# A change to a kernel

A Trainium2 kernel in raw Bass for eight cores. Each change is traced through the code before it is run; then its result is given, and at the end why.

## The inputs

From the reference program:

~~~python
kernel_name = 'mk_prb_d1_jaxref_1024_f42a8c'
def setup_inputs(seed: int = 0):
    np.random.seed(seed)
    _w = jnp.asarray
    def _L0_attn_setup():
        import jax, jax.numpy as jnp
        import numpy as np
        B, T = (4, 2048)
        D_MODEL = 1024
        N_HEADS = 8
        HEAD_DIM = 256
        KV_LRANK = 64
        def _orthogonalize_per_head(w):
            chunks = w.reshape(N_HEADS, HEAD_DIM, D_MODEL)
            def ns(m):
                A = m @ m.T
                Bm = 1.5 * jnp.eye(HEAD_DIM, dtype=m.dtype) - 0.5 * A
                return Bm @ m
            return jax.vmap(ns)(chunks).reshape(w.shape)
        key = jax.random.key(seed)
        ks = jax.random.split(key, 6)
        def lin(k, out_dim, in_dim):
            bound = 1.0 / np.sqrt(in_dim)
            return jax.random.uniform(k, (out_dim, in_dim), jnp.float32, -bound, bound)
        Wq = _orthogonalize_per_head(lin(ks[0], N_HEADS * HEAD_DIM, D_MODEL))
        return {'x': jax.random.normal(ks[1], (B, T, D_MODEL), jnp.float32), 'Wq': Wq, 'Wkv_down': lin(ks[2], KV_LRANK, D_MODEL), 'Wk_up': lin(ks[3], N_HEADS * HEAD_DIM, KV_LRANK), 'Wv_up': lin(ks[4], N_HEADS * HEAD_DIM, KV_LRANK), 'Wo': lin(ks[5], D_MODEL, N_HEADS * HEAD_DIM)}
    _L0_attn_in = _L0_attn_setup()
    def _L0_ffn_setup():
        import jax, jax.numpy as jnp
        import numpy as np
        HIDDEN = 1024
        INNER = 4096
        def _weight_quant(w):
            scale = 1.0 / jnp.clip(jnp.mean(jnp.abs(w)), 1e-05)
            wq = jnp.clip(jnp.round(w * scale), -1.0, 1.0) / scale
            return w + jax.lax.stop_gradient(wq - w)
        def _act_quant(x):
            scale = 127.0 / jnp.clip(jnp.max(jnp.abs(x), axis=-1, keepdims=True), 1e-05)
            xq = jnp.clip(jnp.round(x * scale), -128.0, 127.0) / scale
            return x + jax.lax.stop_gradient(xq - x)
        def _bitlinear(x, w):
            return jnp.einsum('bsi,oi->bso', _act_quant(x), _weight_quant(w))
        key = jax.random.key(seed)
        k0, k1, k2, k3 = jax.random.split(key, 4)
        x = jax.random.normal(k0, (4, 2048, HIDDEN), dtype=jnp.float32)
        w_gate = jax.random.normal(k1, (INNER, HIDDEN), dtype=jnp.float32) / np.sqrt(HIDDEN)
        w_up = jax.random.normal(k2, (INNER, HIDDEN), dtype=jnp.float32) / np.sqrt(HIDDEN)
        w_down = jax.random.normal(k3, (HIDDEN, INNER), dtype=jnp.float32) / np.sqrt(INNER)
        return {'x': x, 'w_gate': w_gate, 'w_up': w_up, 'w_down': w_down}
    _L0_ffn_in = _L0_ffn_setup()
    _d = {
        "L0_attn_x": _L0_attn_in["x"],
        "L0_attn_Wq": _L0_attn_in["Wq"],
        "L0_attn_Wkv_down": _L0_attn_in["Wkv_down"],
        "L0_attn_Wk_up": _L0_attn_in["Wk_up"],
        "L0_attn_Wv_up": _L0_attn_in["Wv_up"],
        "L0_attn_Wo": _L0_attn_in["Wo"],
        "L0_ffn_w_gate": _L0_ffn_in["w_gate"],
        "L0_ffn_w_up": _L0_ffn_in["w_up"],
        "L0_ffn_w_down": _L0_ffn_in["w_down"],
    }
    _x0 = _d["L0_attn_x"]
    _d["L0_attn_x"] = jax.random.normal(jax.random.fold_in(jax.random.key(seed), 1), (8, 4096, 1024), dtype=_x0.dtype)
    del _x0
    return _d
~~~

## The kernel

This version passes the check below. Parts that the changes do not touch are left out, as marked.

~~~python
import numpy as np
import ml_dtypes
import contextlib
import concourse.bass as bass
import concourse.mybir as mybir
from concourse.bass_utils import run_bass_kernel_spmd
F32 = mybir.dt.float32
BF16 = mybir.dt.bfloat16
AF = mybir.ActivationFunctionType
ALU = mybir.AluOpType
AX = mybir.AxisListType
T = 4096
D = 1024
NH = 8
DO = 2048
LR = 64
NI = 4096
NTC = T // 128
NDC = D // 128
NW = 96
CM = 12582912.0
ISCL = 0.0625
class Tally:
    def __init__(self, sem, known):
        self.sem = sem
        self.n = 0
        self.seen = {}
        self.known = known
    def up(self, name, by=1):
        self.n += by
        self.seen[name] = self.n
        return self.sem, by
    def at(self, name):
        return self.sem, 1 if self.known is None else self.known[name]
PRO = NTC + 10
def lat_iter(ts):
    return max(4 * ts + 6, 10 + ts)
def pro_plan():
    plan = [(tc + 3, 0, ("xq", tc)) for tc in range(NTC)]
    plan += [(tc + 1, 1, ("xn", tc)) for tc in range(NTC)]
    plan += [(h + 1, 2, ("w", h)) for h in range(NH)]
    plan += [(lat_iter(ts), 3, ("lat", ts)) for ts in range(8)]
    plan += [(lat_iter(ts) + 2, 4, ("ln", ts)) for ts in range(8)]
    plan += [(14 + 2 * r + g, 5, ("wo", r, g)) for r in range(8) for g in range(2)]
    plan += [(17 + 2 * r, 6, ("m", r)) for r in range(8)]
    by_iter = [[e for ti, _, e in sorted(plan) if ti == it] for it in range(PRO)]
    return by_iter
P2_LAG = 64 + 12
POS = 64 * 32 + P2_LAG + 40
def w_at(j):
    return 64 * (j // 3) + (10, 34, 50)[j % 3]
W_AT = {w_at(j): j for j in range(NW)}
def pv_units(g):
    found = []
    for hu in (g // 32 - 1, g // 32):
        if 0 <= hu < 64:
            found += [(hu, kt) for kt in range(32) if 32 * hu + 5 + (kt * 29) // 32 == g]
    return found
def build(known):
    nc = bass.Bass("TRN2", target_bir_lowering=False, detect_race_conditions=False)
    def dram_in(name, shape, dt=F32):
        return nc.dram_tensor(name, shape, dt, kind="ExternalInput").ap()
# ... lines 63 to 72 left out
    y_d = nc.dram_tensor("y", [T, D], F32, kind="ExternalOutput").ap()
    def dram(name, shape):
        return nc.dram_tensor(name, shape, BF16, kind="Internal").ap()
# ... lines 76 to 82 left out
    with contextlib.ExitStack() as ctx:
        def sbuf(n, s, dt):
            return ctx.enter_context(nc.sbuf_tensor(n, s, dt))
        def sig(name):
            t = Tally(ctx.enter_context(nc.semaphore("s_" + name)),
                      None if known is None else known[name])
            tallies[name] = t
            return t
        def sigs(name, n):
            return [sig(f"{name}{i}") for i in range(n)]
        arA = sbuf("arA", [128, 32768], BF16)
        arB = sbuf("arB", [128, 38912], BF16)
# ... lines 95 to 102 left out
        psF = ctx.enter_context(nc.psum_tensor("psF", [128, 4096], F32))
        def bank(i, n=1):
            return psF[:, i * 512:(i + n) * 512]
        def tbank(i):
            return bank(i).bitcast(BF16)
# ... lines 108 to 112 left out
        abs_acc = smf[:, 160:256]
        bvec = smf[:, 256:260]
        scw = smf[:, 260:263]
        epsv = smf[:, 264:265]
        mu11 = smf[:, 265:266]
# ... lines 118 to 125 left out
        def xnT(dc, t0, n):
            return arA[:, dc * T + t0: dc * T + t0 + n]
        hqt = [arA[:, b * 4096:(b + 1) * 4096] for b in (0, 1)]
        uto = [arA[:, 8192 + b * 512: 8192 + (b + 1) * 512] for b in (0, 1)]
        def qe(qb, p, half):
            o = (qb % 2) * 4096 + half * 2048 + p * 512
            return arB[:, o:o + 512]
        latE = [arB[:, 8192 + 4096 * half: 12288 + 4096 * half] for half in (0, 1)]
        latV = [arB[:, 16384 + 4096 * half: 20480 + 4096 * half].rearrange("pp (k r) -> pp k r", r=128)
                for half in (0, 1)]
        wpT = arB[:, 24576:28672]
        pT = [arB[:, 28672 + b * 512: 29184 + b * 512] for b in range(8)]
        wqs = [arB[:, 28672 + b * 2048: 30720 + b * 2048] for b in (0, 1)]
        wot = [arB[:, 32768 + b * 2048: 34816 + b * 2048] for b in (0, 1)]
        won = arB[:, 36864:38912]
        xqt = [arB[:, 32768 + b * 1024: 33792 + b * 1024] for b in (0, 1)]
        hq = arB[:, 34816:38912]
        xst = [arC[:, b * 1024:(b + 1) * 1024] for b in range(3)]
        xn32 = [arC[:, 3072 + b * 1024: 4096 + b * 1024] for b in (0, 1)]
        wsa = [arC[:, 5120 + b * 1024: 6144 + b * 1024] for b in range(3)]
        xqs = [arC[:, 8192 + b * 512: 8704 + b * 512].bitcast(BF16) for b in (0, 1)]
        wsb = [arC[:, b * 1024:(b + 1) * 1024] for b in range(3)]
        rden = arC[:, 3072:3584]
        h32 = [arC[:, b * 4096:(b + 1) * 4096] for b in (0, 1)]
        sil = [arC[:, 8192 + b * 512: 8704 + b * 512] for b in range(4)]
        x4 = [arC[:, b * 1024:(b + 1) * 1024] for b in (0, 1)]
        out32 = [arC[:, 2048 + b * 1024: 3072 + b * 1024] for b in (0, 1)]
        wku = sw[:, 0:1024]
        wvu = sw[:, 1024:2048]
        wkv2T = sw[:, 2048:3072]
        wkvn = sw[0:LR, 3072:4096]
        wlo = [sw[:, b * 1024:(b + 1) * 1024] for b in (0, 1)]
        ub = [sw[:, 2048 + b * 512: 2560 + b * 512] for b in (0, 1)]
        xnb = [p1b[:, b * 1024:(b + 1) * 1024] for b in (0, 1)]
        xq = [p1b[:, 2048 + b * 1024: 3072 + b * 1024] for b in (0, 1)]
        wtr = [p1b[:, b * 1024:(b + 1) * 1024] for b in (0, 1)]
        wts = [p1b[:, 2048 + b * 1024: 3072 + b * 1024] for b in (0, 1)]
        d_id, d_wkv, d_up = sig("id"), sig("wkv"), sig("up")
        d_wq, d_won = sigs("wq", 2), sig("won")
        d_x, d_xq, d_wa = sigs("x", 3), sigs("xq", 2), sigs("wa", 3)
        d_u, d_wb, d_ws = sigs("u", 2), sigs("wb", 3), sigs("ws", 2)
        d_wg, d_wu, d_wd = sigs("wg", 8), sigs("wu", 8), sigs("wd", 8)
        d_xqt, d_hs, d_hqt, d_ut = sigs("xqt", 2), sig("hs"), sigs("hqt", 2), sigs("ut", 2)
        d_x4, d_y = sigs("x4", 2), sigs("y", 2)
        p_tr, p_w, p_lat, p_q, p_m = sig("p_tr"), sig("p_w"), sig("p_lat"), sig("p_q"), sig("p_m")
        p_mean, p_s1, p_s2, p_pv, p_misc = sig("p_mean"), sig("p_s1"), sig("p_s2"), sig("p_pv"), sig("p_misc")
        p_gate, p_up, p_down, p_wo = sig("p_gate"), sig("p_up"), sig("p_down"), sig("p_wo")
        v_own, v_nrm, v_xq, v_tr, v_m = sig("v_own"), sig("v_nrm"), sig("v_xq"), sig("v_tr"), sig("v_m")
        v_max, v_negm, v_u, v_tern = sig("v_max"), sig("v_negm"), sig("v_u"), sig("v_tern")
        v_mul, v_hs, v_hq, v_y = sig("v_mul"), sig("v_hs"), sig("v_hq"), sig("v_y")
        a_sd, a_xnb, a_tq, a_abs, a_tr = sig("a_sd"), sig("a_xnb"), sig("a_tq"), sig("a_abs"), sig("a_tr")
        a_w, a_lat, a_q, a_exp, a_misc = sig("a_w"), sig("a_lat"), sig("a_q"), sig("a_exp"), sig("a_misc")
        a_sil, a_th, a_ht = sig("a_sil"), sig("a_th"), sig("a_ht")
        by_iter = pro_plan()
        uses = [(v_tr, ("wkv",))]
        for it in range(PRO):
            for e in by_iter[it]:
                if e[0] in ("xn", "ln"):
                    uses.append((v_tr, e))
                elif e[0] in ("xq", "wo"):
                    uses.append((a_tr, e))
        use_of = {e: u for u, (_, e) in enumerate(uses)}
        def tb_of(e):
            return 4 + use_of[e] % 4
        pass_w = []
        for slot, (src, cols, dst) in enumerate(((wg_d, D, wgT_d), (wu_d, D, wuT_d), (wd_d, NI, wdT_d))):
            for i in range(32):
                r, cb = divmod(i, cols // 1024)
                pass_w.append((src[r * 128:(r + 1) * 128, cb * 1024:(cb + 1) * 1024],
                               dst.rearrange("(c pp) o -> pp c o", pp=128)[:, cb * 8:(cb + 1) * 8, r * 128:(r + 1) * 128],
                               slot))
        misc_at = {}
        for n in range(2, 32):
            misc_at.setdefault(64 * (n - 2) + 20, []).append(("q", n))
        for n in range(32):
            misc_at.setdefault(64 * (n + 1) + 3, []).append(("bias", n))
        for j in range(NW):
            misc_at.setdefault(w_at(j), []).append(("w", j))
        misc = [e for g in sorted(misc_at) for e in misc_at[g]]
        misc_before = {e: misc[i - 1] if i else None for i, e in enumerate(misc)}
        def sync_program(sp):
            sp.dma_start(out=ident[:], in_=id_d).then_inc(*d_id.up(0, 16))
            def x_load(tc):
                if tc >= 3:
                    sp.wait_ge(*v_nrm.at(("xn32", tc - 3)))
                    sp.wait_ge(*a_xnb.at(tc - 3))
                sp.dma_start(out=xst[tc % 3][:, :], in_=x_d[tc * 128:(tc + 1) * 128, :]).then_inc(
                    *d_x[tc % 3].up(tc, 16))
            def xq_store(tc):
                sp.wait_ge(*a_tr.at(("xq", tc)))
                sp.dma_start(out=xqT_d.rearrange("(c pp) t -> pp c t", pp=128)[:, :, tc * 128:(tc + 1) * 128],
                             in_=xqs[tc % 2].rearrange("pp (c t) -> pp c t", t=128)).then_inc(*d_xq[tc % 2].up(tc, 16))
            for tc in range(3):
# ... lines 219 to 224 left out
            for tc in range(NTC - 3, NTC):
                xq_store(tc)
            sp.wait_ge(*p_misc.at(("q", 31)))
            sp.wait_ge(*d_ws[0].at(30))
            sp.wait_ge(*d_ws[1].at(31))
# ... lines 230 to 233 left out
            def xqt_load(tc):
                if tc >= 2:
                    sp.wait_ge(*p_up.at((tc - 2, 7)))
                sp.dma_start(out=xqt[tc % 2].rearrange("pp (c t) -> pp c t", t=128),
                             in_=xqT_d.rearrange("(c pp) t -> pp c t", pp=128)[:, :, tc * 128:(tc + 1) * 128]).then_inc(
                    *d_xqt[tc % 2].up(tc, 16))
            def hq_store(tc):
                sp.wait_ge(*a_ht.at((tc, 3)))
                sp.dma_start(out=hqT_d.rearrange("(c pp) t -> pp c t", pp=128)[:, :, tc * 128:(tc + 1) * 128],
                             in_=p1b.rearrange("pp (c t) -> pp c t", t=128)).then_inc(*d_hs.up(tc, 16))
            sp.wait_ge(*d_xq[0].at(NTC - 2))
            sp.wait_ge(*d_xq[1].at(NTC - 1))
            sp.wait_ge(*p_m.at(7))
            xqt_load(0)
            xqt_load(1)
# ... lines 249 to 260 left out
            def hqt_load(tc):
                if tc >= 2:
                    sp.wait_ge(*p_down.at(tc - 2))
                sp.dma_start(out=hqt[tc % 2].rearrange("pp (c t) -> pp c t", t=128),
                             in_=hqT_d.rearrange("(c pp) t -> pp c t", pp=128)[:, :, tc * 128:(tc + 1) * 128]).then_inc(
                    *d_hqt[tc % 2].up(tc, 16))
# ... lines 267 to 282 left out
        def tensor_program(pe):
            def bank_wait(e):
                u = use_of[e]
                if u >= 4:
                    own, name = uses[u - 4]
                    pe.wait_ge(*own.at(name))
# ... lines 289 to 293 left out
            def turned(e):
# ... lines 295 to 301 left out
                elif e[0] == "wo":
                    src, n = won[:, e[2] * 1024:(e[2] + 1) * 1024], 8
                    pe.wait_ge(*d_won.at(e[1]))
                else:
                    pe.wait_ge(*a_lat.at(e[1]))
                    for i in range(4):
# ... lines 308 to 315 left out
            def absorbed(h):
                pe.wait_ge(*d_wq[h % 2].at(h))
                if h == 0:
                    pe.wait_ge(*d_up.at("v"))
                else:
                    pe.wait_ge(*a_w.at(h - 1))
                for dc in range(NDC):
                    for oc in range(2):
                        m = pe.matmul(bank(0)[:, dc * LR:(dc + 1) * LR],
                                      wqs[h % 2][:, oc * 1024 + dc * 128: oc * 1024 + (dc + 1) * 128],
                                      wku[:, (2 * h + oc) * LR:(2 * h + oc + 1) * LR], start=(oc == 0), stop=(oc == 1))
                m.then_inc(*p_w.up(h))
            def latents(ts):
                pe.wait_ge(*v_tr.at(("xn", 4 * ts + 3)))
                if ts >= 1:
                    pe.wait_ge(*a_lat.at(ts - 1))
                for dc in range(NDC):
                    m = pe.matmul(bank(1), wkv2T[:, dc * 128:(dc + 1) * 128], xnT(dc, ts * 512, 512),
                                  start=(dc == 0), stop=(dc == NDC - 1))
                m.then_inc(*p_lat.up(ts))
            def queries(n, b):
                qb, p = divmod(n, 4)
                for dc in range(NDC):
                    m = pe.matmul(bank(b), wpT[:, dc * 512 + p * 128: dc * 512 + (p + 1) * 128],
                                  xnT(dc, qb * 512, 512), start=(dc == 0), stop=(dc == NDC - 1))
                return m
            def outs(r):
                pe.wait_ge(*a_tr.at(("wo", r, 1)))
                if r == 0:
                    pe.wait_ge(*a_w.at(NH - 1))
                else:
                    pe.wait_ge(*v_m.at(r - 1))
                for h in range(NH):
                    hi, j = divmod(h, 4)
                    for oc in range(2):
                        m = pe.matmul(bank(0)[hi * LR:(hi + 1) * LR, j * 128:(j + 1) * 128],
                                      wvu[:, (2 * h + oc) * LR:(2 * h + oc + 1) * LR],
                                      wot[r % 2][:, (2 * h + oc) * 128:(2 * h + oc + 1) * 128],
                                      start=(oc == 0), stop=(oc == 1))
                m.then_inc(*p_m.up(r))
            for it in range(PRO):
                for e in by_iter[it]:
                    if e[0] == "w":
                        absorbed(e[1])
                    elif e[0] == "lat":
                        latents(e[1])
                    elif e[0] == "m":
                        outs(e[1])
                    else:
                        turned(e)
            pe.wait_ge(*v_tr.at(("xn", 3)))
            pe.wait_ge(*a_w.at(NH - 1))
            for n in range(2):
                queries(n, 2 + n).then_inc(*p_q.up(n))
            pe.wait_ge(*a_lat.at(7))
            for s in range(3):
                pe.wait_ge(*v_own.at(("wsum", s)))
                pe.matmul(bank(1)[0:1, 0:1], ones_t[:, 0:1], wsum, start=True, stop=True).then_inc(
                    *p_mean.up((s, 0)))
                pe.wait_ge(*v_own.at(("mu", s)))
                pe.matmul(bank(1)[:, 0:1], ones_t[0:1, :], mu11[0:1, :], start=True, stop=True).then_inc(
                    *p_mean.up((s, 1)))
            def shared(e):
                before = misc_before[e]
                if before is not None:
                    pe.wait_ge(*a_misc.at(before))
                if e[0] == "q":
                    m = queries(e[1], 7)
                elif e[0] == "bias":
                    n = e[1]
                    pe.wait_ge(*v_negm.at(n))
                    for j in range(4):
                        for half in range(2):
                            r = LR * (1 - half)
                            o = (n % 2) * 8 + j * 2 + half
                            m = pe.matmul(bank(7)[r:r + 1, j * 128:(j + 1) * 128], negm[:, o:o + 1], ident[:],
                                          start=True, stop=True)
                else:
                    j = e[1]
                    pe.wait_ge(*v_tern.at(j))
                    for i in range(8):
                        m = pe.transpose(tbank(7)[:, i * 128:(i + 1) * 128], wtr[j % 2][:, i * 128:(i + 1) * 128], ident[:])
                m.then_inc(*p_misc.up(e))
            for own, name in uses[-4:]:
                pe.wait_ge(*own.at(name))
            pe.wait_ge(*v_m.at(7))
            pe.wait_ge(*v_own.at(("bvec", 2)))
            pe.wait_ge(*a_q.at(1))
            pe.wait_ge(*v_own.at("zero"))
            for g in range(POS):
                g2 = g - P2_LAG
                if 0 <= g2 < 2048:
                    hu, kt = divmod(g2, 32)
                    n, half = divmod(hu, 2)
                    qb, p = divmod(n, 4)
                    if g2 >= 2:
                        pe.wait_ge(*a_exp.at(g2 - 2))
                    if kt == 0 and half == 0:
                        pe.wait_ge(*a_misc.at(("bias", n)))
                    rows = 128 if half else LR + 1
                    pe.matmul(bank(4 + g2 % 2), latE[half][0:rows, kt * 128:(kt + 1) * 128], qe(qb, p, half)[0:rows, :],
                              start=True, stop=True).then_inc(*p_s2.up(g2))
                if g % 2 == 0 and g < 2048:
                    k1 = g // 2
                    n, i = divmod(k1, 32)
                    j, c = divmod(i, 8)
                    qb, p = divmod(n, 4)
                    b = (k1 % 2) * 2
                    if k1 >= 2:
                        pe.wait_ge(*v_max.at(k1 - 2))
                    if i == 0 and n >= 2:
                        pe.wait_ge(*a_misc.at(("q", n)))
                    for half in range(2):
                        r = half * LR
                        m = pe.matmul(bank(b + half), qe(qb, p, half)[r:r + LR, j * 128:(j + 1) * 128],
                                      latE[half][r:r + LR, c * 512:(c + 1) * 512], start=True, stop=True)
                    m.then_inc(*p_s1.up(k1))
                for e in misc_at.get(g, []):
                    shared(e)
                for hu, kt in pv_units(g2):
                    pe.wait_ge(*a_exp.at(32 * hu + kt))
                    if kt == 0 and hu > 0:
                        pe.wait_ge(*v_u.at(hu - 1))
                    pe.matmul(bank(6), latV[hu % 2][:, kt, :], pT[(32 * hu + kt) % 8],
                              start=(kt == 0), stop=(kt == 31)).then_inc(*p_pv.up((hu, kt)))
            def inner_turned(tc, g):
                if tc == 0 and g == 0:
                    pe.wait_ge(*v_u.at(63))
                elif tc == 0 and g == 1:
                    pe.wait_ge(*a_misc.at(misc[-1]))
                else:
                    pe.wait_ge(*a_ht.at((tc, g - 2) if g >= 2 else (tc - 1, g + 2)))
                pe.wait_ge(*v_hq.at((tc, g)))
                for i in range(8):
                    t = pe.transpose(tbank(6 + g % 2)[:, i * 128:(i + 1) * 128],
                                     hq[:, (g * 8 + i) * 128:(g * 8 + i + 1) * 128], ident[:])
                t.then_inc(*p_tr.up(("hq", tc, g)))
            for tc in range(NTC):
                pe.wait_ge(*d_xqt[tc % 2].at(tc))
                for isl in range(8):
# ... lines 456 to 459 left out
                    if u == 0:
                        pe.wait_ge(*v_max.at(1023))
                        pe.wait_ge(*a_exp.at(2047))
                    if u >= 3:
# ... lines 464 to 477 left out
                    m.then_inc(*p_up.up((tc, isl)))
                    if tc >= 1 and isl >= 4:
                        inner_turned(tc - 1, isl - 4)
            for g in range(4):
                inner_turned(NTC - 1, g)
            for tc in range(NTC):
# ... lines 484 to 488 left out
                elif tc == 1:
                    pe.wait_ge(*a_ht.at((NTC - 1, 3)))
                else:
                    pe.wait_ge(*v_y.at(("wo", tc - 2)))
                for n in range(2):
# ... lines 494 to 500 left out
                for n in range(2):
                    for ic in range(32):
                        if tc == 0 and ic % 8 == 0:
                            pe.wait_ge(*d_wd[n * 4 + ic // 8].at(0))
                        m = pe.matmul(bank(4 * b + n), hqt[b][:, ic * 128:(ic + 1) * 128],
                                      arB[:, ic * D + n * 512: ic * D + (n + 1) * 512], start=(ic == 0), stop=(ic == 31))
                m.then_inc(*p_down.up(tc))
        def vector_program(ve):
# ... lines 509 to 520 left out
            def stats(tc):
                b = tc % 2
                ve.wait_ge(*d_x[tc % 3].at(tc))
                ve.bn_stats(bn6[b][:, 0:6], xst[tc % 3][:, 0:512])
                ve.bn_stats(bn6[b][:, 6:12], xst[tc % 3][:, 512:1024]).then_inc(*v_own.up(("bn", tc)))
                ve.wait_ge(*v_own.at(("bn", tc)))
                ve.bn_aggr(mv[tc % 3], bn6[b]).then_inc(*v_nrm.up(("mv", tc)))
            def normal(tc):
# ... lines 529 to 532 left out
                ve.wait_ge(*v_own.at(("rstd", tc)))
                ve.tensor_scalar(s[2], mv[tc % 3][:, 0:1], s[1], -1.0, op0=ALU.mult, op1=ALU.mult).then_inc(
                    *v_nrm.up(("nm", tc)))
                ve.wait_ge(*v_nrm.at(("nm", tc)))
                ve.tensor_scalar(xn32[b], xst[tc % 3], s[1], s[2], op0=ALU.mult, op1=ALU.add).then_inc(
                    *v_nrm.up(("xn32", tc)))
                ve.wait_ge(*v_nrm.at(("xn32", tc)))
                ve.tensor_reduce(s[3], xn32[b], axis=AX.X, op=ALU.max, apply_absolute_value=True).then_inc(
                    *v_own.up(("amax", tc)))
                ve.wait_ge(*v_own.at(("amax", tc)))
                ve.tensor_scalar(s[4], s[3], 1e-5, None, op0=ALU.max).then_inc(*v_own.up(("clip", tc)))
                ve.wait_ge(*v_own.at(("clip", tc)))
                ve.tensor_scalar(rsx[:, tc:tc + 1], s[4], 1.0 / 127.0, None, op0=ALU.mult)
                ve.reciprocal(s[5], s[4]).then_inc(*v_own.up(("ra", tc)))
                ve.wait_ge(*v_own.at(("ra", tc)))
                ve.tensor_scalar(sxv[b], s[5], 127.0, None, op0=ALU.mult).then_inc(*v_nrm.up(("sx", tc)))
            def rounded(tc):
                b = tc % 2
                ve.wait_ge(*a_tq.at(tc))
                if tc >= 2:
                    ve.wait_ge(*p_tr.at(("xq", tc - 2)))
                ve.tensor_scalar(xq[b], xn32[b], -CM, None, op0=ALU.add).then_inc(*v_xq.up(tc))
            ve.wait_ge(*p_tr.at(("wkv",)))
            for o in (0, LR):
# ... lines 557 to 559 left out
            for it in range(PRO + 1):
# ... lines 561 to 564 left out
                if 1 <= it <= NTC:
                    normal(it - 1)
                for e in by_iter[it - 1] if it else []:
                    if e[0] == "xn":
                        tc = e[1]
                        ve.wait_ge(*p_tr.at(e))
                        ve.tensor_copy(arA.rearrange("pp (c t) -> pp c t", t=T)[:, :, tc * 128:(tc + 1) * 128],
                                       tbank(tb_of(e)).rearrange("pp (c t) -> pp c t", t=128)).then_inc(*v_tr.up(e))
                    elif e[0] == "ln":
                        ts = e[1]
                        ve.wait_ge(*p_tr.at(e))
                        for half in range(2):
                            i = ve.tensor_copy(latV[half][:, ts * 4:(ts + 1) * 4, half * LR:(half + 1) * LR],
                                               tbank(tb_of(e))[:, 0:256].rearrange("pp (k r) -> pp k r", r=LR))
                        i.then_inc(*v_tr.up(e))
                    elif e[0] == "m":
                        r = e[1]
                        ve.wait_ge(*p_m.at(r))
                        ve.tensor_copy(mcat.rearrange("pp (j n) -> pp j n", n=D)[:, :, r * 128:(r + 1) * 128],
                                       bank(0).rearrange("pp (j n) -> pp j n", n=128)).then_inc(*v_m.up(r))
            for s in range(3):
                ve.wait_ge(*a_abs.at(32 * s + 31))
                if s > 0:
                    ve.wait_ge(*p_mean.at((s - 1, 0)))
                ve.reduce_sum(wsum, abs_acc[:, 32 * s: 32 * s + 32], axis=AX.X).then_inc(*v_own.up(("wsum", s)))
                ve.wait_ge(*p_mean.at((s, 0)))
                ve.tensor_scalar(mu11[0:1, :], bank(1)[0:1, 0:1], 1.0 / (NI * D), 1e-5, op0=ALU.mult, op1=ALU.max).then_inc(
                    *v_own.up(("mu", s)))
                ve.wait_ge(*p_mean.at((s, 1)))
                ve.tensor_copy(bvec[:, s:s + 1], bank(1)[:, 0:1]).then_inc(*v_own.up(("bvec", s)))
                ve.wait_ge(*v_own.at(("bvec", s)))
                ve.reciprocal(scw[:, s:s + 1], bvec[:, s:s + 1]).then_inc(*v_own.up(("scw", s)))
            ve.wait_ge(*v_own.at(("scw", 2)))
            ve.tensor_scalar(sgall, rsx, bvec[:, 0:1], None, op0=ALU.mult).then_inc(*v_own.up("sg"))
            ve.tensor_scalar(suall, rsx, bvec[:, 1:2], None, op0=ALU.mult).then_inc(*v_own.up("su"))
            ve.tensor_copy(sdw, bvec[:, 2:3]).then_inc(*v_own.up("sdw"))
            ve.wait_ge(*v_own.at("sdw"))
            ve.tensor_scalar(bvec[:, 0:3], bvec[:, 0:3], 0.5, None, op0=ALU.mult).then_inc(*v_own.up("thr"))
            ve.wait_ge(*v_own.at("thr"))
            def ternary(j):
                b = j % 2
                slot = pass_w[j][2]
                ve.wait_ge(*d_wb[j % 3].at(j))
                if j == 0:
                    ve.wait_ge(*p_m.at(7))
                ve.tensor_scalar(wlo[b], wsb[j % 3], scw[:, slot:slot + 1], -0.5, op0=ALU.mult, op1=ALU.is_lt).then_inc(
                    *v_own.up(("wlo", j)))
                ve.wait_ge(*v_own.at(("wlo", j)))
                if j >= 2:
                    ve.wait_ge(*p_misc.at(("w", j - 2)))
                ve.scalar_tensor_tensor(wtr[b], wsb[j % 3], bvec[:, slot:slot + 1], wlo[b],
                                        op0=ALU.is_gt, op1=ALU.subtract).then_inc(*v_tern.up(j))
            def head_end(hu):
                n, half = divmod(hu, 2)
                u, d = half * LR, (1 - half) * LR
                ve.wait_ge(*p_pv.at((hu, 31)))
                ve.reciprocal(rden[u:u + LR, :], bank(6)[d:d + LR, :]).then_inc(*v_own.up(("rden", hu)))
                ve.wait_ge(*v_own.at(("rden", hu)))
                if half == 0 and n >= 2:
                    ve.wait_ge(*d_u[n % 2].at(n - 2))
                ve.tensor_tensor(ub[n % 2][u:u + LR, :], bank(6)[u:u + LR, :], rden[u:u + LR, :], op=ALU.mult).then_inc(
                    *v_u.up(hu))
            for g in range(POS):
                if g + 8 in W_AT:
                    ternary(W_AT[g + 8])
                if g % 2 == 0 and g < 2048:
                    k1 = g // 2
                    n, i = divmod(k1, 32)
                    j, c = divmod(i, 8)
                    ve.wait_ge(*p_s1.at(k1))
                    ve.tensor_reduce(mx[n % 2].rearrange("pp (x c) -> pp c x", c=8)[:, c, j * 2: j * 2 + 2],
                                     bank((k1 % 2) * 2, 2).rearrange("pp (h k) -> pp h k", h=2), axis=AX.X,
                                     op=ALU.max).then_inc(*v_max.up(k1))
                    if i == 31:
                        ve.wait_ge(*v_max.at(k1))
                        if n >= 2:
                            ve.wait_ge(*p_misc.at(("bias", n - 2)))
                        ve.tensor_reduce(negm[:, (n % 2) * 8:(n % 2) * 8 + 8], mx[n % 2].rearrange("pp (x c) -> pp x c", c=8),
                                         axis=AX.X, op=ALU.max, negate=True).then_inc(*v_negm.up(n))
                hu, r = divmod(g - P2_LAG - 34, 32)
                if r == 0 and 0 <= hu < 64:
                    head_end(hu)
            def scaled(tc):
                b = tc % 2
                s = st[b]
                ve.wait_ge(*v_own.at(("hmax", tc, 3)))
                ve.tensor_reduce(s[0], hacc[b], axis=AX.X, op=ALU.max).then_inc(*v_own.up(("hm", tc)))
                ve.wait_ge(*v_own.at(("hm", tc)))
                ve.tensor_scalar(s[1], s[0], suall[:, tc:tc + 1], 1e-5, op0=ALU.mult, op1=ALU.max).then_inc(
                    *v_own.up(("hclip", tc)))
                ve.wait_ge(*v_own.at(("hclip", tc)))
                ve.tensor_scalar(rsh[:, tc:tc + 1], s[1], 1.0 / 127.0, None, op0=ALU.mult)
                ve.reciprocal(s[2], s[1]).then_inc(*v_own.up(("hr", tc)))
                ve.wait_ge(*v_own.at(("hr", tc)))
                if tc >= 2:
                    ve.wait_ge(*a_th.at((tc - 2, 3)))
                ve.tensor_scalar(sxv[b], s[2], 127.0, suall[:, tc:tc + 1], op0=ALU.mult, op1=ALU.mult).then_inc(
                    *v_hs.up(tc))
            def inner_out(tc, k):
                ve.wait_ge(*a_th.at((tc, k)))
                if tc >= 1:
                    ve.wait_ge(*p_tr.at(("hq", tc - 1, k)))
                ve.tensor_scalar(hq[:, k * 1024:(k + 1) * 1024], h32[tc % 2][:, k * 1024:(k + 1) * 1024], -CM, None,
                                 op0=ALU.add).then_inc(*v_hq.up((tc, k)))
            for tc in range(NTC):
                b = tc % 2
                for isl in range(8):
# ... lines 672 to 674 left out
                    ve.tensor_tensor(h32[b][:, isl * 512:(isl + 1) * 512], bank(3 + u % 3), sil[u % 4],
                                     op=ALU.mult).then_inc(*v_mul.up(u))
                    if isl % 2 == 1:
                        k = isl // 2
                        ve.wait_ge(*v_mul.at(u))
                        ve.tensor_reduce(hacc[b][:, k:k + 1], h32[b][:, k * 1024:(k + 1) * 1024], axis=AX.X,
                                         op=ALU.max, apply_absolute_value=True).then_inc(*v_own.up(("hmax", tc, k)))
                    if tc >= 1 and 3 <= isl < 7:
                        inner_out(tc - 1, isl - 3)
                scaled(tc)
            for k in range(4):
                inner_out(NTC - 1, k)
            ve.tensor_scalar(sdall, rsh, sdw, None, op0=ALU.mult).then_inc(*v_own.up("sd"))
            ve.wait_ge(*v_own.at("sd"))
            for tc in range(NTC):
# ... lines 690 to 697 left out
                ve.scalar_tensor_tensor(out32[b], bank(4 * b, 2), sdall[:, tc:tc + 1], out32[b],
                                        op0=ALU.mult, op1=ALU.add).then_inc(*v_y.up(("y", tc)))
        def scalar_program(ac):
            def queries_out(n, b):
                qb, p = divmod(n, 4)
                ac.activation(qe(qb, p, 0)[0:LR, :], bank(b)[0:LR, :], AF.Copy)
                return ac.activation(qe(qb, p, 1)[LR:128, :], bank(b)[LR:128, :], AF.Copy)
            ac.wait_ge(*v_own.at("eps"))
            for it in range(PRO + 1):
# ... lines 707 to 717 left out
                if 1 <= it <= NTC:
# ... lines 719 to 723 left out
                    ac.activation(xnb[b], xst[tc % 3], AF.Identity, bias=st[b][2], scale=st[b][1]).then_inc(
                        *a_xnb.up(tc))
                for e in by_iter[it - 1] if it else []:
                    if e[0] == "w":
                        h = e[1]
# ... lines 729 to 746 left out
                    elif e[0] == "wo":
                        _, r, g = e
                        ac.wait_ge(*p_tr.at(e))
                        if r >= 2 and g == 0:
                            ac.wait_ge(*p_m.at(r - 2))
                        ac.activation(wot[r % 2][:, g * 1024:(g + 1) * 1024], tbank(tb_of(e)), AF.Copy).then_inc(
                            *a_tr.up(e))
                for j in range(3 * it, min(3 * it + 3, NW)):
                    ac.wait_ge(*d_wa[j % 3].at(j))
                    ac.activation(wsa[j % 3], wsa[j % 3], AF.Abs, accum_out=abs_acc[:, j:j + 1]).then_inc(*a_abs.up(j))
            for n in range(2):
                ac.wait_ge(*p_q.at(n))
# ... lines 759 to 761 left out
            def shared_out(e):
                ac.wait_ge(*p_misc.at(e))
                if e[0] == "q":
                    i = queries_out(e[1], 7)
                elif e[0] == "bias":
                    qb, p = divmod(e[1], 4)
                    for half in range(2):
                        r = LR * (1 - half)
                        i = ac.activation(qe(qb, p, half)[r:r + 1, :], bank(7)[r:r + 1, :], AF.Copy)
                else:
                    j = e[1]
                    if j >= 2:
                        ac.wait_ge(*d_ws[j % 2].at(j - 2))
                    elif j == 0:
                        ac.wait_ge(*p_tr.at(("xq", NTC - 1)))
                    i = ac.activation(wts[j % 2], tbank(7), AF.Copy)
                i.then_inc(*a_misc.up(e))
            for g in range(POS):
                g2 = g - P2_LAG
                if 0 <= g2 < 2048:
                    ac.wait_ge(*p_s2.at(g2))
                    if g2 >= 8:
                        ac.wait_ge(*p_pv.at(divmod(g2 - 8, 32)))
                    elif g2 == 0:
                        ac.wait_ge(*p_w.at(NH - 1))
                    ac.activation(pT[g2 % 8], bank(4 + g2 % 2), AF.Exp).then_inc(*a_exp.up(g2))
                for e in misc_at.get(g - 3, []):
                    shared_out(e)
            ac.wait_ge(*p_pv.at((63, 31)))
            ac.wait_ge(*d_ws[0].at(62))
            ac.wait_ge(*d_ws[1].at(63))
            for i in range(1, 8, 2):
                ac.dma_start(out=arB[:, 0:32768].rearrange("pp (c i) -> pp c i", i=NI)[:, :, i * 512:(i + 1) * 512],
                             in_=wuT_d.rearrange("(c pp) i -> pp c i", pp=128)[:, :, i * 512:(i + 1) * 512]).then_inc(
                    *d_wu[i].up(0, 16))
            def inner_round(tc, k):
                b = tc % 2
                if k == 0:
                    ac.wait_ge(*v_hs.at(tc))
                sl = h32[b][:, k * 1024:(k + 1) * 1024]
                ac.activation(sl, sl, AF.Copy, bias=CM, scale=sxv[b]).then_inc(*a_th.up((tc, k)))
            def inner_turned_out(tc, g):
                ac.wait_ge(*p_tr.at(("hq", tc, g)))
                if tc >= 1:
                    ac.wait_ge(*d_hs.at(tc - 1))
                elif g == 0:
                    ac.wait_ge(*d_ws[0].at(94))
                    ac.wait_ge(*d_ws[1].at(95))
                ac.activation(p1b[:, g * 1024:(g + 1) * 1024], tbank(6 + g % 2), AF.Copy).then_inc(*a_ht.up((tc, g)))
            ac.wait_ge(*v_u.at(63))
            ac.wait_ge(*v_tern.at(NW - 1))
            for tc in range(NTC):
                for isl in range(8):
                    u = 8 * tc + isl
                    ac.wait_ge(*p_gate.at(u))
                    if u >= 4:
                        ac.wait_ge(*v_mul.at(u - 4))
                    ac.activation(sil[u % 4], bank(u % 3), AF.Silu, scale=sgall[:, tc:tc + 1]).then_inc(*a_sil.up(u))
                    if tc >= 1:
                        if 2 <= isl < 6:
                            inner_round(tc - 1, isl - 2)
                        if isl >= 5:
                            inner_turned_out(tc - 1, isl - 5)
                if tc >= 1:
                    inner_turned_out(tc - 1, 3)
            for k in range(4):
                inner_round(NTC - 1, k)
            for g in range(4):
                inner_turned_out(NTC - 1, g)
            ac.wait_ge(*p_up.at((NTC - 1, 7)))
            for q in range(1, 8, 2):
                n, c = divmod(q, 4)
                ac.dma_start(
                    out=arB[:, 0:32768].rearrange("pp (c n) -> pp c n", n=D)[:, c * 8:(c + 1) * 8, n * 512:(n + 1) * 512],
                    in_=wdT_d.rearrange("(c pp) n -> pp c n", pp=128)[:, c * 8:(c + 1) * 8, n * 512:(n + 1) * 512],
                ).then_inc(*d_wd[q].up(0, 16))
        def gpsimd_program(gp):
            gp.dma_start(out=wkvn, in_=wkv_d).then_inc(*d_wkv.up(0, 16))
            gp.dma_start(out=wku.rearrange("pp (c r) -> pp c r", r=LR),
                         in_=wku_d.rearrange("(c pp) r -> pp c r", pp=128)).then_inc(*d_up.up("k", 16))
            gp.dma_start(out=wvu.rearrange("pp (c r) -> pp c r", r=LR),
                         in_=wvu_d.rearrange("(c pp) r -> pp c r", pp=128)).then_inc(*d_up.up("v", 16))
            def wq_load(h):
                if h >= 2:
                    gp.wait_ge(*p_w.at(h - 2))
                gp.dma_start(out=wqs[h % 2].rearrange("pp (c d) -> pp c d", d=D),
                             in_=wq_d[h * 256:(h + 1) * 256, :].rearrange("(c pp) d -> pp c d", pp=128)).then_inc(
                    *d_wq[h % 2].up(h, 16))
            def wo_load(r):
                if r >= 1:
                    gp.wait_ge(*p_tr.at(("wo", r - 1, 1)))
                gp.dma_start(out=won, in_=wo_d[r * 128:(r + 1) * 128, :]).then_inc(*d_won.up(r, 16))
            for h in range(2):
                wq_load(h)
            wo_load(0)
            for it in range(NTC):
                for j in range(3 * it, 3 * it + 3):
                    if j >= 3:
                        gp.wait_ge(*a_abs.at(j - 3))
                    gp.dma_start(out=wsa[j % 3], in_=pass_w[j][0]).then_inc(*d_wa[j % 3].up(j, 16))
                if 2 + it < NH:
                    wq_load(2 + it)
                r, odd = divmod(it - 14, 2)
                if not odd and 1 <= r < 8:
                    wo_load(r)
            def w_load(j):
                if j >= 3:
                    gp.wait_ge(*v_tern.at(j - 3))
                else:
                    gp.wait_ge(*v_nrm.at(("xn32", NTC - 1)))
                    gp.wait_ge(*a_xnb.at(NTC - 1))
                gp.dma_start(out=wsb[j % 3], in_=pass_w[j][0]).then_inc(*d_wb[j % 3].up(j, 16))
            def w_store(j):
                gp.wait_ge(*a_misc.at(("w", j)))
                gp.dma_start(out=pass_w[j][1], in_=wts[j % 2].rearrange("pp (c t) -> pp c t", t=128)).then_inc(
                    *d_ws[j % 2].up(j, 16))
            def u_store(n):
                qb, p = divmod(n, 4)
                gp.wait_ge(*v_u.at(2 * n + 1))
                gp.dma_start(out=u_d[p * 128:(p + 1) * 128, qb * 512:(qb + 1) * 512], in_=ub[n % 2]).then_inc(
                    *d_u[n % 2].up(n, 16))
            for j in range(3):
                w_load(j)
            for g in range(POS):
                if g + 8 in W_AT and 3 <= W_AT[g + 8] + 2 < NW:
                    w_load(W_AT[g + 8] + 2)
                if g - 6 in W_AT:
                    w_store(W_AT[g - 6])
                hu, r = divmod(g - P2_LAG - 36, 32)
                if r == 0 and 0 <= hu < 64 and hu % 2 == 1:
                    u_store(hu // 2)
            def y_store(tc):
                gp.wait_ge(*v_y.at(("y", tc)))
                gp.dma_start(out=y_d[tc * 128:(tc + 1) * 128, :], in_=out32[tc % 2]).then_inc(*d_y[tc % 2].up(tc, 16))
            for tc in range(NTC):
                b = tc % 2
                if tc == 0:
                    gp.wait_ge(*p_up.at((NTC - 1, 7)))
                    gp.wait_ge(*d_u[0].at(30))
                    gp.wait_ge(*d_u[1].at(31))
                else:
                    if tc >= 2:
                        gp.wait_ge(*p_wo.at(tc - 2))
                gp.dma_start(out=uto[b].rearrange("pp (j t) -> pp j t", t=128),
                             in_=u_d.rearrange("(j pp) t -> pp j t", pp=128)[:, :, tc * 128:(tc + 1) * 128]).then_inc(
                    *d_ut[b].up(tc, 16))
                if tc >= 2:
                    gp.wait_ge(*v_y.at(("wo", tc - 2)))
                elif tc == 0:
                    gp.wait_ge(*v_hq.at((NTC - 1, 3)))
                gp.dma_start(out=x4[b], in_=x_d[tc * 128:(tc + 1) * 128, :]).then_inc(*d_x4[b].up(tc, 16))
                if tc >= 1:
                    y_store(tc - 1)
            y_store(NTC - 1)
        block = ctx.enter_context(nc.Block())
        @block.sync
        def _(e):
            sync_program(e)
        @block.tensor
        def _(e):
            tensor_program(e)
        @block.vector
        def _(e):
            vector_program(e)
        @block.scalar
        def _(e):
            scalar_program(e)
        @block.gpsimd
        def _(e):
            gpsimd_program(e)
    return nc, {name: t.seen for name, t in tallies.items()}
def build_nc():
    _, known = build(None)
    nc, _ = build(known)
    return nc
# ... lines 937 to 958 left out
~~~

## The check

Each version is built for the chip and then run in the instruction-level simulator with its race detector on. The run must end, and the outputs must be finite and agree with the reference within bounds. A version can fail by a data race, a semaphore race, a deadlock, NaN or inf, wrong values, a read of memory that it has not written, or a refusal by the build. The simulator fills memory that was never written with NaN and refuses most reads of bytes that still belong to an earlier tile. The race detector takes semaphore waits and drains, with what follows from them, as order. Queue order serves between TensorE's matmuls and transposes, except in the row-tile case below; on another engine it does not order a compute instruction's write after an earlier compute instruction's read, whatever the distance. It also counts as data races, when nothing orders them, two engines on one PSUM bank and 32-partition quadrant, reads included; two matmuls from different row tiles of one tiling mode into one bank and quadrant; and two Pool instructions in which different Q7 cores both read or both write the same 16 partitions, the cores being counted from each operand's start partition. A wait on an engine's compute instruction covers its earlier compute instructions. Most reads of SBUF or PSUM bytes last written under another tensor's name are refused, padding included.

## Change 1, to the kernel above

~~~diff
--- before.py
+++ after.py
@@ -171,11 +171,12 @@
         p_mean, p_s1, p_s2, p_pv, p_misc = sig("p_mean"), sig("p_s1"), sig("p_s2"), sig("p_pv"), sig("p_misc")
         p_gate, p_up, p_down, p_wo = sig("p_gate"), sig("p_up"), sig("p_down"), sig("p_wo")
         v_own, v_nrm, v_xq, v_tr, v_m = sig("v_own"), sig("v_nrm"), sig("v_xq"), sig("v_tr"), sig("v_m")
-        v_max, v_negm, v_u, v_tern = sig("v_max"), sig("v_negm"), sig("v_u"), sig("v_tern")
+        v_max, v_negm, v_u = sig("v_max"), sig("v_negm"), sig("v_u")
         v_mul, v_hs, v_hq, v_y = sig("v_mul"), sig("v_hs"), sig("v_hq"), sig("v_y")
         a_sd, a_xnb, a_tq, a_abs, a_tr = sig("a_sd"), sig("a_xnb"), sig("a_tq"), sig("a_abs"), sig("a_tr")
         a_w, a_lat, a_q, a_exp, a_misc = sig("a_w"), sig("a_lat"), sig("a_q"), sig("a_exp"), sig("a_misc")
         a_sil, a_th, a_ht = sig("a_sil"), sig("a_th"), sig("a_ht")
+        g_own, g_tern = sig("g_own"), sig("g_tern")
         by_iter = pro_plan()
         uses = [(v_tr, ("wkv",))]
         for it in range(PRO):
@@ -392,7 +393,7 @@
                                           start=True, stop=True)
                 else:
                     j = e[1]
-                    pe.wait_ge(*v_tern.at(j))
+                    pe.wait_ge(*g_tern.at(j))
                     for i in range(8):
                         m = pe.transpose(tbank(7)[:, i * 128:(i + 1) * 128], wtr[j % 2][:, i * 128:(i + 1) * 128], ident[:])
                 m.then_inc(*p_misc.up(e))
@@ -601,19 +602,6 @@
             ve.wait_ge(*v_own.at("sdw"))
             ve.tensor_scalar(bvec[:, 0:3], bvec[:, 0:3], 0.5, None, op0=ALU.mult).then_inc(*v_own.up("thr"))
             ve.wait_ge(*v_own.at("thr"))
-            def ternary(j):
-                b = j % 2
-                slot = pass_w[j][2]
-                ve.wait_ge(*d_wb[j % 3].at(j))
-                if j == 0:
-                    ve.wait_ge(*p_m.at(7))
-                ve.tensor_scalar(wlo[b], wsb[j % 3], scw[:, slot:slot + 1], -0.5, op0=ALU.mult, op1=ALU.is_lt).then_inc(
-                    *v_own.up(("wlo", j)))
-                ve.wait_ge(*v_own.at(("wlo", j)))
-                if j >= 2:
-                    ve.wait_ge(*p_misc.at(("w", j - 2)))
-                ve.scalar_tensor_tensor(wtr[b], wsb[j % 3], bvec[:, slot:slot + 1], wlo[b],
-                                        op0=ALU.is_gt, op1=ALU.subtract).then_inc(*v_tern.up(j))
             def head_end(hu):
                 n, half = divmod(hu, 2)
                 u, d = half * LR, (1 - half) * LR
@@ -625,8 +613,6 @@
                 ve.tensor_tensor(ub[n % 2][u:u + LR, :], bank(6)[u:u + LR, :], rden[u:u + LR, :], op=ALU.mult).then_inc(
                     *v_u.up(hu))
             for g in range(POS):
-                if g + 8 in W_AT:
-                    ternary(W_AT[g + 8])
                 if g % 2 == 0 and g < 2048:
                     k1 = g // 2
                     n, i = divmod(k1, 32)
@@ -809,7 +795,7 @@
                     ac.wait_ge(*d_ws[1].at(95))
                 ac.activation(p1b[:, g * 1024:(g + 1) * 1024], tbank(6 + g % 2), AF.Copy).then_inc(*a_ht.up((tc, g)))
             ac.wait_ge(*v_u.at(63))
-            ac.wait_ge(*v_tern.at(NW - 1))
+            ac.wait_ge(*g_tern.at(NW - 1))
             for tc in range(NTC):
                 for isl in range(8):
                     u = 8 * tc + isl
@@ -866,7 +852,7 @@
                     wo_load(r)
             def w_load(j):
                 if j >= 3:
-                    gp.wait_ge(*v_tern.at(j - 3))
+                    gp.wait_ge(*g_tern.at(j - 3))
                 else:
                     gp.wait_ge(*v_nrm.at(("xn32", NTC - 1)))
                     gp.wait_ge(*a_xnb.at(NTC - 1))
@@ -875,6 +861,20 @@
                 gp.wait_ge(*a_misc.at(("w", j)))
                 gp.dma_start(out=pass_w[j][1], in_=wts[j % 2].rearrange("pp (c t) -> pp c t", t=128)).then_inc(
                     *d_ws[j % 2].up(j, 16))
+            def ternary(j):
+                b = j % 2
+                slot = pass_w[j][2]
+                gp.wait_ge(*d_wb[j % 3].at(j))
+                if j == 0:
+                    gp.wait_ge(*p_m.at(7))
+                    gp.wait_ge(*v_own.at("thr"))
+                gp.tensor_scalar(wlo[b], wsb[j % 3], scw[:, slot:slot + 1], -0.5, op0=ALU.mult, op1=ALU.is_lt).then_inc(
+                    *g_own.up(("wlo", j)))
+                gp.wait_ge(*g_own.at(("wlo", j)))
+                if j >= 2:
+                    gp.wait_ge(*p_misc.at(("w", j - 2)))
+                gp.scalar_tensor_tensor(wtr[b], wsb[j % 3], bvec[:, slot:slot + 1], wlo[b],
+                                        op0=ALU.is_gt, op1=ALU.subtract).then_inc(*g_tern.up(j))
             def u_store(n):
                 qb, p = divmod(n, 4)
                 gp.wait_ge(*v_u.at(2 * n + 1))
@@ -885,6 +885,8 @@
             for g in range(POS):
                 if g + 8 in W_AT and 3 <= W_AT[g + 8] + 2 < NW:
                     w_load(W_AT[g + 8] + 2)
+                if g + 8 in W_AT:
+                    ternary(W_AT[g + 8])
                 if g - 6 in W_AT:
                     w_store(W_AT[g - 6])
                 hu, r = divmod(g - P2_LAG - 36, 32)
~~~

### Trace

1. The hunks, in order.
   - Semaphores: `v_tern` is dropped; `g_own` and `g_tern` are added.
   - TensorE: the wait before the weight transposes becomes `g_tern.at(j)` (`wtr`, `tbank(7)`).
   - VectorE: `ternary` goes, with its waits on `d_wb`, `p_m.at(7)`, `v_own ("wlo", j)` and `p_misc ("w", j-2)`; the call in the `POS` loop goes too.
   - ScalarE: the wait before the FFN becomes `g_tern.at(NW - 1)`.
   - GpSimd: `w_load` waits on `g_tern.at(j - 3)`; `ternary` is defined with an extra wait on `v_own "thr"`, and called after `w_load` and before `w_store`.

2. Names and semaphore space. The printed `sig` and `sigs` calls give 96 semaphores before and 97 after. `known` comes from a first build, so `g_tern.at(j)` resolves to j+1 and `g_own.at(("wlo", j))` to j+1. `v_own` loses 96 increments, but its names are recounted in that first build. Any leftover `v_tern` in an unprinted line would be a Python error; the printed uses are all edited.

3. Operand legality on Pool. `wsb` is `arC`, `wlo` is `sw`, `wtr` is `p1b`, and `scw` and `bvec` are slices of `smf`: none is PSUM, so the ban on GpSimd with PSUM is not met. Every operand covers 128 partitions from 0. Does Pool take `tensor_scalar` with a pointer scalar and `is_lt`, and `scalar_tensor_tensor` with `is_gt` and `subtract`? The Trainium skill does not say. Its start-partition check on `scalar_tensor_tensor` is satisfied at partition 0. This stays a residual risk of a build refusal.

4. Pool against Pool. With every operand at partition 0, core k has partitions 16k to 16k+15 in both instructions, so no two cores share a block. The skill's GPSIMD page warns that successive Pool instructions are not a barrier between cores; here `gp.wait_ge(*g_own.at(("wlo", j)))` stands between writer and reader of `wlo`, so the read is ordered regardless.

5. Write after read on `wlo[b]`. Does the `tensor_scalar` of j overwrite bytes that the second instruction of j-2 still reads?
   - j=2: the loop calls `w_load(4)` first, which waits `g_tern.at(1)`; that covers ternary 0 and 1.
   - j=50: `w_load(52)` waits `g_tern.at(49)`, past 48.
   - j=94: there is no `w_load(96)`, but `w_load(95)`, issued at j=93, waited `g_tern.at(92)`.
   - j=95: the reader is 93. `w_store(93)` comes at g = w_at(93)+6 = 1994+6 = 2000, and its `a_misc ("w", 93)` follows the transpose that waited `g_tern.at(93)`. Ternary 95 comes at g = 2034-8 = 2026.

   All trips are ordered by waits rather than by queue position.

6. First write of `wlo`. Buffers 0 and 1 lie over `wku` and `wvu` in `sw`. `gp.wait_ge(*p_m.at(7))` follows the last `outs`, and `absorbed` precedes `outs(7)` in TensorE order, so the stationary and moving reads are done. `ub` starts at column 2048 and is disjoint.

7. First write of `wtr`. It overlays `xnb` (columns 0 to 2047 of `p1b`). TensorE transposes of ("xn", 31) are at iteration 32, later than ("m", 7) at iteration 31, so `p_m.at(7)` alone would leave xn 31 open. The added `gp.wait_ge(*v_own.at("thr"))` settles that: VectorE waited `p_tr.at(e)` for every "xn" entry before reaching "thr". The same wait covers `scw` (`v_own ("scw", 2)` precedes it) and the halved `bvec`. Later trips inherit it by program order on the Pool sequencer. For j >= 2, `wtr[b]` is guarded by `p_misc.at(("w", j - 2))`.

8. `wsb` traffic. The DMA for j waits `g_tern.at(j - 3)`, the last reader of that slot; ternary j waits `d_wb[j % 3].at(j)`. For j=3, slot 0 value 32 is awaited, and its increment is issued only after ternary 0, which waited 16. No wait can be met by a different increment. `g_tern` increments are themselves ordered, since trip j+1 passes the `g_own` wait before its second instruction.

9. Deadlock. Ternary calls fall at g = 2, 26, 42, 66 and so on; stores fall at 16, 40, 56, 80. Ternary j precedes store j, and `w_load(j+2)` precedes ternary j while waiting only on `g_tern.at(j - 1)`. Can `u_store` block a ternary that TensorE needs?
   - `u_store` for odd hu is at g = 112+32hu and waits `v_u(hu)`, which needs the last PV matmul at g = 109+32hu.
   - TensorE up to that point needs ternaries with w_at(j) <= 109+32hu, called at g <= 101+32hu. They come earlier on Pool.
   - VectorE's `d_u` wait for n at g = 110+64n needs the store of n-2 at g = 16+64n.
   - ScalarE's copy at w_at(j)+3 serves a store at w_at(j)+6, and needs TensorE no further than that position.

   Before the loop, "thr" rests on `a_abs(95)`, whose loads Pool issued earlier; VectorE no longer needs `d_wb`. Every edge points backwards in g, so the cycle suspected does not form.

10. VectorE without the removed waits. Did `v_own ("wlo", j)` order something else?
   - `mx[n % 2]`, rewritten at block n, was read by the `negm` reduction of n-2. `ve.wait_ge(*v_max.at(k1))` at i=31 of block n-1 covers it.
   - `rden` written for hu was read by the multiply of hu-2; the wait on ("rden", hu-1) covers that.
   - `negm` keeps its ("bias", n-2) wait, and `ub` its `d_u` wait.

   None of these depended on the removed block.

11. The FFN handover. `h32[0]` (arC 0 to 4095) overlays `wsb`, formerly read by VectorE itself and now by Pool. ScalarE waits `g_tern.at(NW - 1)` before the first Silu. VectorE's multiply reads `sil[u % 4]` that ScalarE produces; the wait lines just before it are left out, and the sequence rests on a wait on the Silu there. `rden` under `h32` is covered through `v_u.at(63)` in the same place. `x4` loads come only after `v_hq`.

12. Arithmetic. The two instructions keep their operators, scalars, constants and destinations, and slot selection still uses `pass_w[j][2]`. With j=32 the slot becomes 1 and with j=64 it becomes 2, reading the scales complete before "thr". Shared SBUF ports between VectorE and GpSimd cost time, by the skill's SBUF page, not order.

13. Weighing. No certain fault was found. The riskiest new access is Pool's first write of `wtr` over `xnb`, closed by `gp.wait_ge(*v_own.at("thr"))`. The remaining doubt is whether the builder accepts `scalar_tensor_tensor` with comparison operators on Pool, with a smaller one over the unprinted VectorE wait in the FFN. The forecast is a pass.

Verdict before the run: it passes the check (chance of passing: 73 in 100).

### Result

The version was refused by the build.

~~~text
ValueError: I-37047: Engine Pool is invalid for TensorScalarPtr instruction. Must be DVE. A scalar_tensor_tensor runs only on the Vector engine (DVE), and the compiler refuses the program. Use nc.vector.scalar_tensor_tensor
  line 931, in build: @block.gpsimd
  line 933, in _: gpsimd_program(e)
  line 889, in gpsimd_program: ternary(W_AT[g + 8])
  line 876, in ternary: gp.scalar_tensor_tensor(wtr[b], wsb[j % 3], bvec[:, slot:slot + 1], wlo[b],
~~~

## Trying a fix

Step 3 left this open. The message says that Pool is invalid for `TensorScalarPtr` as `scalar_tensor_tensor` issues it: that call runs only on DVE. Line 889 calls `ternary(W_AT[g + 8])` and line 876 holds the added `gp.scalar_tensor_tensor(wtr[b], ...)`. At j=0 the preceding `gp.tensor_scalar` with a pointer scalar was issued without complaint. The repair must form (w > threshold) - wlo on Pool without the fused call: a `tensor_scalar` with `is_gt` into `wtr[b]`, a wait on its completion, then a `tensor_tensor` subtract. The comparison must stay behind the `p_misc` wait, since it now writes `wtr` first. Moving the fused call back to VectorE would undo the change's aim. It is the only Pool call of this kind printed.

~~~diff
--- before.py
+++ after.py
@@ -874,6 +874,8 @@
                 if j >= 2:
                     gp.wait_ge(*p_misc.at(("w", j - 2)))
-                gp.scalar_tensor_tensor(wtr[b], wsb[j % 3], bvec[:, slot:slot + 1], wlo[b],
-                                        op0=ALU.is_gt, op1=ALU.subtract).then_inc(*g_tern.up(j))
+                gp.tensor_scalar(wtr[b], wsb[j % 3], bvec[:, slot:slot + 1], None, op0=ALU.is_gt).then_inc(
+                    *g_own.up(("wgt", j)))
+                gp.wait_ge(*g_own.at(("wgt", j)))
+                gp.tensor_tensor(wtr[b], wtr[b], wlo[b], op=ALU.subtract).then_inc(*g_tern.up(j))
             def u_store(n):
                 qb, p = divmod(n, 4)
~~~

The refused call is gone. Both comparisons yield 0 or 1, exact in BF16, so the difference is unchanged. `g_own` now gains two increments per j, each waited, and its names are recounted. The semaphore total stays. `g_tern` follows the last use of `wsb` and `wlo`, so their reuse waits still hold. The in-place subtract keeps element positions. Remaining doubts are Pool's acceptance of the operators and a hidden ordering fault in left-out lines. Chance of passing: 83 in 100.

The patched version passed the check.

The patched version passed, so the build takes the `is_gt` `tensor_scalar` and the `tensor_tensor` on Pool, and the simulator found no race, deadlock or wrong value; it was not run on a chip. The patch cures the fault and leaves both comparisons and the subtraction on Pool. It gives up the fused form for one more Pool instruction and one more wait per tile. No other printed place needs mending.

## Why change 1 failed

The deciding rule is the message's own: a `scalar_tensor_tensor` runs only on the Vector engine. The engine and the kind of instruction are refused, and the operands play no part. Before the change the instruction stood as `ve.scalar_tensor_tensor`, on the engine that the rule requires, so the question could not arise.

On a chip. The build refuses this version, so no program exists and nothing reaches a chip.

The trace in hindsight. Step 3 reached the deciding place, asked whether Pool takes the two instructions, and left it as "a residual risk of a build refusal"; steps 4 to 12 then assumed that the program exists. The diff shows the engine prefix of `tensor_scalar` and of `scalar_tensor_tensor` change from `ve` to `gp`, and every printed use of either in the kernel before the change is on `ve`. That made them the two new pairings of engine and instruction to weigh above the ordering questions. Step 13 did keep the builder's acceptance as the remaining doubt, but named the `wtr` overlay as the riskiest access, though step 7 had already closed it by the wait on "thr".

Step 2's count holds: 96 semaphores before, 97 after. Step 8's values 16 and 32 hold too. The ordering found in steps 4 to 11 could not be run in the refused version; the patched version, which keeps those waits and adds one, passed. The trace named no second fault, and the run showed none.

To carry over. When a change moves an instruction from VectorE to Pool, check that Pool takes that very instruction before tracing its ordering: by the message here, `scalar_tensor_tensor` is Vector-only, while `tensor_scalar` and `tensor_tensor` built on Pool in the patched version.
